# A change to a kernel

A Trainium2 kernel in raw Bass. Each change is traced through the code before it is run; then its result is given, and at the end why.

## The inputs

The reference program's inputs, by name, type and shape:

~~~text
x: float32 [16, 256, 512]
ctx_2048: float32 [16, 256, 512]
mask_1x1xSxS2_fc1: float32 [1, 1, 256, 256]
mask_Bx1xSxS2_ff1: float32 [16, 1, 256, 256]
L0_xattn_ln1_s: float32 [512]
L0_xattn_ln1_b: float32 [512]
L0_xattn_w_qkv: float32 [512, 1536]
L0_xattn_b_qkv: float32 [1536]
L0_xattn_w_ao: float32 [512, 512]
L0_xattn_b_ao: float32 [512]
L0_xattn_ln2_s: float32 [512]
L0_xattn_ln2_b: float32 [512]
L0_xattn_w_q: float32 [512, 512]
L0_xattn_b_q: float32 [512]
L0_xattn_w_kv: float32 [512, 1024]
L0_xattn_b_kv: float32 [1024]
L0_xattn_w_co: float32 [512, 512]
L0_xattn_b_co: float32 [512]
L0_xattn_ln3_s: float32 [512]
L0_xattn_ln3_b: float32 [512]
L0_xattn_w1: float32 [512, 2048]
L0_xattn_b1: float32 [2048]
L0_xattn_w2: float32 [2048, 512]
L0_xattn_b2: float32 [512]
L1_xattn_theta_w: float32 [128, 256]
L1_xattn_theta_b: float32 [128]
L1_xattn_phi_w: float32 [128, 256]
L1_xattn_phi_b: float32 [128]
L1_xattn_g_w: float32 [128, 256]
L1_xattn_g_b: float32 [128]
L1_xattn_w_w: float32 [256, 128]
L1_xattn_w_b: float32 [256]
L1_xattn_bn_gamma: float32 [256]
L1_xattn_bn_beta: float32 [256]
L1_xattn_bn_mean: float32 [256]
L1_xattn_bn_var: float32 [256]
~~~

## The kernel

This version passes the check below. Parts that the changes do not touch are left out, as marked.

~~~python
from contextlib import ExitStack
import numpy as np
import concourse.bass as bass
import concourse.mybir as mybir
F32 = mybir.dt.float32
F32R = mybir.dt.float32r
ALU = mybir.AluOpType
ACT = mybir.ActivationFunctionType
P = 128
B, S, H = 16, 256, 512
NH, HD = 16, 32
KT = H // P
# ... lines 13 to 20 left out
FT = FF // P
# ... lines 22 to 24 left out
DMA = 16
# ... lines 26 to 32 left out
def f32(ap):
    return ap.bitcast(F32)
def column(ap):
    return ap.rearrange("(t p) -> p t", p=P)
def across(ap):
    n = ap.shape[0]
    return ap.rearrange("(a n) -> a n", a=1).broadcast_to([P, n])
# ... lines 40 to 46 left out
        self.before, self.k, self.turn, self.per_turn = 0, 0, 0, 0
    def enter(self, turn, per_turn):
        assert per_turn % 2 == 0
        self.before, self.k, self.turn, self.per_turn = self.before + self.k, 0, turn, per_turn
    def leave(self, turns):
        assert self.k == self.per_turn
        self.before, self.k, self.turn = self.before + turns * self.per_turn, 0, 0
# ... lines 54 to 64 left out
    def sem(self, name):
        self.all_sems.append(self.stack.enter_context(self.nc.semaphore(f"{self.tag}_{name}")))
        return self.all_sems[-1]
# ... lines 68 to 84 left out
def nonlocal_phase(nc, a, m2t_dram, cb_dram):
    OC = S // P
    with ExitStack() as stack:
# ... lines 88 to 116 left out
        ld_c, made, pe_prep, po, fixed = (r.sem(n) for n in ("ld_c", "made", "pe_prep", "po", "fixed"))
# ... lines 118 to 134 left out
        def _(sp):
            def small_load(dst, src):
                sp.dma_start(dst, src, allow_slow_non_contiguous=True).then_inc(ld_c, DMA)
# ... lines 138 to 143 left out
            for k, n in enumerate(("bn_gamma", "bn_beta", "bn_mean", "bn_var", "w_b")):
                small_load(bn[:, k, :], column(a[n]))
            small_load(pg_bias[:, 0:CI], across(a["phi_b"]))
            small_load(pg_bias[:, CI:], across(a["g_b"]))
            sp.dma_start(theta_b[:, :], column(a["theta_b"]), allow_slow_non_contiguous=True).then_inc(ld_c, DMA)
# ... lines 149 to 168 left out
        def _(pool):
            make_identity(pool, ident, made)
            pool.memset(half[:, :], -0.5).then_inc(po, 1)
            pool.wait_ge(ld_c, CONSTS * DMA)
# ... lines 173 to 177 left out
        def _(pe):
            pe.wait_ge(made, 2)
            pe.wait_ge(ld_c, CONSTS * DMA)
# ... lines 181 to 237 left out
        def _(act):
            act.wait_ge(pe_prep, 1)
            act.activation(pg_h[:, :, :], big[:, 0:OC, 0:2 * CI], ACT.Copy).then_inc(wh_done, 1)
            def hi(b, par):
# ... lines 242 to 252 left out
            def step(b, par):
                if not (isinstance(b, int) and b == B - 1):
                    hi(b + 1, 1 - par)
                out(b - 1, 1 - par)
            hi(0, 0)
            hi(1, 1)
# ... lines 259 to 261 left out
        def _(dve):
# ... lines 263 to 270 left out
            link(dve.tensor_tensor(fix0[:, :], bn[:, 4, :], bn[:, 2, :], ALU.subtract))
# ... lines 272 to 277 left out
            dve.tensor_tensor(pg_l[:, :, :], big[:, 0:OC, 0:2 * CI], f32(pg_h[:, :, :]), ALU.subtract).then_inc(wl_done, 1)
            dve.wait_ge(pe_prep, 2)
            dve.tensor_copy(w_t[:, :], small[:, 0, 0:S]).then_inc(wt_done, 1)
            def lo(b, par):
                dve.wait_ge(split_h, b + 1)
                wait(dve, mm_pg, 2 * b - 2)
                dve.tensor_tensor(ctx_l[:, par, :, :], ctx[:, par, :, :], f32(ctx_h[:, par, :, :]), ALU.subtract)\
# ... lines 285 to 296 left out
            def step(b, par):
                if not (isinstance(b, int) and b == B - 1):
                    lo(b + 1, 1 - par)
                add_bias(b, par)
                bias(b - 1, 1 - par)
            lo(0, 0)
            lo(1, 1)
# ... lines 304 to 306 left out
def attention_phase(nc, tag, rows, context, mask, weights, biases, out_bias, ln_s, ln_b, out):
    cross = context is not None
    with ExitStack() as stack:
# ... lines 310 to 359 left out
        made, half_ok, ld_c = r.sem("made"), r.sem("half_ok"), r.sem("ld_c")
        ld_ln = r.sem("ld_ln")
# ... lines 362 to 364 left out
        w_hi, w_lo = r.sem("w_hi"), r.sem("w_lo")
# ... lines 366 to 382 left out
        n_consts = 3 + 1
# ... lines 384 to 408 left out
        if cross:
            BEFORE = [*E[:2], "split 1", "statistics", *E[2:], "normalise", "bias 1", *K_[:2], *X, "split 0", "bias 0",
                      Q[0], "split 2", "bias 2", "scores", "split 3", Q[1], "maxima", K_[2], Q[2], K_[3], Q[3], *V]
        else:
            BEFORE = ["statistics", "split 0", "normalise", *X, "bias 0", "split 1", Q[0], "bias 1", "split 2", K_[0],
                      "bias 2", "scores", "split 3", K_[1], Q[1], "maxima", Q[2], K_[2], Q[3], K_[3], *V]
# ... lines 415 to 422 left out
        def phase(eng, before, slot, after):
            units = Units()
            for step in BEFORE:
                if isinstance(step, tuple):
                    before["unit"]((step, units.take()))
                else:
                    name, *part = step.split()
# ... lines 430 to 445 left out
        def _(sp):
            def const(dst, src, sem=ld_c):
                sp.dma_start(dst, src, allow_slow_non_contiguous=True).then_inc(sem, DMA)
            def load_weights(c):
                raw, loaded, _ = raw_of(c)
                for t in range(KT):
                    if place[c] == 3:
                        sp.wait_ge(w_lo, t + 1)
# ... lines 454 to 475 left out
            const(lns[:, :], column(ln_s), ld_ln)
            const(lnb[:, :], column(ln_b), ld_ln)
# ... lines 478 to 482 left out
            for c in range(3):
                const(bias_in[:, c, :], column(biases[c]))
            const(o_bias[:, :], across(out_bias))
# ... lines 486 to 526 left out
        def _(pool):
            def normalise(blk):
                deviations(blk)
                wait_apart(pool, ln_rs, blk + 1)
                for t in range(TT):
                    pool.tensor_scalar(x[:, t, :], x[:, t, :], mv[:, t, 0:1], rstd[:, t:t + 1],
                                       ALU.subtract, ALU.mult).then_inc(ln_x, 1)
# ... lines 534 to 541 left out
            def addend(blk, b):
# ... lines 543 to 545 left out
                pool.tensor_tensor(ma[:, b, :, :], mk[:, b, :, :], whole(0), ALU.subtract).then_inc(m1_ok, 1)
# ... lines 547 to 555 left out
            pool.wait_ge(ld_c, n_consts * DMA)
# ... lines 557 to 575 left out
        def _(pe):
# ... lines 577 to 581 left out
            def fold_bias(c):
# ... lines 583 to 585 left out
                pe.wait_ge(ld_ln, 2 * DMA)
# ... lines 587 to 593 left out
            def steps_of(item, blk, first):
# ... lines 595 to 598 left out
                def transposes():
# ... lines 600 to 604 left out
                    src = x[:, n, :] if kind == "x" else e[:, n % 2, :]
                    for f in range(KT):
                        last = pe.transpose(o[:, f * P:(f + 1) * P], src[:, f * P:(f + 1) * P], ident[:, :])
# ... lines 608 to 614 left out
                def step(t):
                    if t == 0:
                        occupy(unit, bank, blk)
                        if first:
                            pe.wait_ge(w_lo, (place[part] + 1) * KT)
# ... lines 620 to 711 left out
        def _(act):
            def split_weights(c):
                raw, loaded, count = raw_of(c)
                if c == order[0]:
                    act.wait_ge(lns_ok, 1)
                for t in range(KT):
                    act.wait_ge(loaded[t], count)
                    act.activation(w_h[:, t, c * H:(c + 1) * H], raw[:, t, :], ACT.Copy,
                                   scale=factor(c, t)).then_inc(w_hi, 1)
            def read(item, blk, first):
# ... lines 722 to 726 left out
                if kind in "xe":
                    dst, sem = (xt_h, x_hi) if kind == "x" else (et_h, e_hi)
                    act.activation(dst[:, :, n * P:(n + 1) * P], o.rearrange("p (f c) -> p f c", f=KT), ACT.Copy)\
                       .then_inc(sem, 1)
                elif kind in "qk":
# ... lines 732 to 735 left out
                    dst, bias, sem = (q_h, bias_q, q_hi) if kind == "q" else (k_h, bias_sum[:, 1, :], k_hi)
                    act.activation(dst[:, n, :], o, ACT.Identity, bias=bias[:, n:n + 1]).then_inc(sem, 1)
# ... lines 738 to 761 left out
            before = {"unit": lambda item: read(item, -1, True), "split": split_weights}
# ... lines 763 to 780 left out
        def _(dve):
            def split_weights(c):
                raw = raw_of(c)[0]
                if c == order[0]:
                    dve.wait_ge(ld_ln, 2 * DMA)
                    dve.tensor_scalar(lns_q[:, :], lns[:, :], scale, None, ALU.mult).then_inc(lns_ok, 1)
                    dve.wait_ge(lns_ok, 1)
                for t in range(KT):
                    dve.wait_ge(w_hi, place[c] * KT + t + 1)
                    hi, lo = f32(w_h[:, t, c * H:(c + 1) * H]), w_l[:, t, c * H:(c + 1) * H]
                    if c < 3 and fold[c]:
                        dve.scalar_tensor_tensor(lo, raw[:, t, :], factor(c, t), hi, ALU.mult, ALU.subtract)\
                           .then_inc(w_lo, 1)
                    else:
                        dve.tensor_tensor(lo, raw[:, t, :], hi, ALU.subtract).then_inc(w_lo, 1)
            def biases_of(c):
                dve.wait_ge(ld_c, n_consts * DMA)
# ... lines 798 to 815 left out
            def read(item, blk):
# ... lines 817 to 822 left out
                if kind in "xe":
                    hi, lo, hi_ok, lo_ok = (xt_h, xt_l, x_hi, x_lo) if kind == "x" else (et_h, et_l, e_hi, e_lo)
                    rows_ = slice(n * P, (n + 1) * P)
                    dve.wait_ge(hi_ok, tb * TT + (n + 1))
                    dve.tensor_tensor(lo[:, :, rows_], o.rearrange("p (f c) -> p f c", f=KT), f32(hi[:, :, rows_]),
                                      ALU.subtract).then_inc(lo_ok, 1)
                elif kind in "qk":
                    hi, lo, bias, hi_ok, lo_ok = (q_h, q_l, bias_q, q_hi, q_lo) if kind == "q" else \
                        (k_h, k_l, bias_sum[:, 1, :], k_hi, k_lo)
                    dve.wait_ge(hi_ok, tb * KT + (n + 1))
                    dve.scalar_tensor_tensor(lo[:, n, :], o, bias[:, n:n + 1], f32(hi[:, n, :]), ALU.add, ALU.subtract)\
# ... lines 834 to 865 left out
            def weighed(blk, g, pv):
                b, f = g // KT, g % KT
                grp = blk * NG + g
                bank, count = pv
                dve.wait_ge(rt_ok, grp + 1)
                wait(dve, c_hi, grp)
                dve.tensor_tensor(cx[:, :], banks[:, bank, 0:S], rt[:, :], ALU.mult).then_inc(cx_ok, 1)
                dve.wait_ge(c_hi, grp + 1)
                cols = slice(b * S, (b + 1) * S)
                dve.scalar_tensor_tensor(ct_l[:, f, cols], cx[:, :], bias_sum[:, 2, f:f + 1], f32(ct_h[:, f, cols]),
                                         ALU.add, ALU.subtract).then_inc(c_lo, 1)
            def normalise():
                dve.wait_ge(ln_rs, 1)
                for t in range(TT):
                    dve.tensor_scalar(x[:, t, :], x[:, t, :], mv[:, t, 0:1], rstd[:, t:t + 1],
                                      ALU.subtract, ALU.mult).then_inc(ln_x, 1)
            def first_maxima():
                for j in range(HPG):
                    maxima(0, 0, j)
            before = {"statistics": lambda: statistics(0), "normalise": normalise, "unit": lambda item: read(item, -1),
                      "split": split_weights, "bias": biases_of, "scores": lambda: mask_scores(0, 0, True),
                      "maxima": first_maxima}
            def slot(blk, g, first, last, pre, pv, post):
                pb, pg = (blk, g - 1) if g else (blk - 1, NG - 1)
                if g == 1 and not last:
                    statistics(blk + 1)
                for item in pre:
                    read(item, blk)
                nb, ng = (blk, g + 1) if g + 1 < NG else (blk + 1, 0)
                more = g + 1 < NG or not last
                if more:
                    mask_scores(nb, ng, False)
                if pv is not None:
                    weighed(pb, pg, pv)
                inverses(blk, g)
                for j in range(HPG):
                    if more:
                        maxima(nb, ng, j)
                    for item in post[j * len(post) // HPG:(j + 1) * len(post) // HPG]:
                        read(item, blk)
            def after(pv, items):
                weighed(NB - 1, NG - 1, pv)
                for item in items:
                    read(item, NB)
            phase(dve, before, slot, after)
def mlp_phase(nc, rows, w1, b1, w2, b2, ln_s, ln_b, m2t_dram, cb_dram, out):
    with ExitStack() as stack:
        r = Room(nc, stack, "M")
        ident = r.sb("ident", [P, P])
        w1_h = r.sb("w1_h", [P, KT, FF], F32R)
        w1_l = r.sb("w1_l", [P, KT, FF], F32R)
        w2_h = r.sb("w2_h", [P, FT, H], F32R)
        w2_l = r.sb("w2_l", [P, FT, H], F32R)
        ln_scale = r.sb("ln_scale", [P, H])
        ln_shift = r.sb("ln_shift", [P, H])
        b1_col = r.sb("b1_col", [P, FT])
        b2_row = r.sb("b2_row", [P, H])
        half = r.sb("half", [P, TT])
        eps = r.sb("eps", [P, TT])
        x = r.sb("x", [P, TT, H])
        stats = r.sb("stats", [P, TT, 6])
        mv = r.sb("mv", [P, TT, 2])
        ve = r.sb("ve", [P, TT])
        rstd = r.sb("rstd", [P, TT])
        xt_h = r.sb("xt_h", [P, KT, TOK], F32R)
        xt_l = r.sb("xt_l", [P, KT, TOK], F32R)
        hf = r.sb("hf", [P, 2, TOK])
        h_h = r.sb("h_h", [P, 2, TOK], F32R)
        h_l = r.sb("h_l", [P, 2, TOK], F32R)
        t_sb = r.sb("t_sb", [P, TT, H])
        t_h = r.sb("t_h", [P, TPB, H], F32R)
        t_l = r.sb("t_l", [P, TPB, H], F32R)
        m2 = r.sb("m2", [P, TPB * S])
        m2_h = r.sb("m2_h", [P, TPB * S], F32R)
        m2_l = r.sb("m2_l", [P, TPB * S], F32R)
        cb = r.sb("cb", [P, BPB, TPB])
        y = r.sb("y", [P, 2, H])
        acc = r.ps("acc", [P, TT, 512])
        hb = r.ps("hb", [P, 2, 512])
        banks = r.ps("banks", [P, 2, 512])
        made, half_ok, ld_c = r.sem("made"), r.sem("half_ok"), r.sem("ld_c")
        ld_w, ld_x, ld_t, ld_m = r.sems("ld_w", 4), r.sems("ld_x", TT), r.sems("ld_t", TT), r.sem("ld_m")
        ld_b = r.sems("ld_b", BPB)
# ... lines 949 to 954 stand in the diff
        a_done, t_bias, t_ok = r.sem("a_done"), r.sem("t_bias"), r.sem("t_ok")
        t_hi, t_lo, m2_hi, m2_lo, y_ok = (r.sem(n) for n in ("t_hi", "t_lo", "m2_hi", "m2_lo", "y_ok"))
# ... lines 957 to 963 stand in the diff
        number = {c: n for n, c in enumerate(chunks)}
        def parts_of(c):
            m, t, quarter = c
            cols = slice(quarter * 512, (quarter + 1) * 512)
            return (w1_h[:, t, cols], w1_l[:, t, cols]) if m == 1 else (w2_h[:, t, :], w2_l[:, t, :])
        AT = {3: (0, 0), 4: (0, 1), 9: (1, 0), 10: (1, 1)}
        TURNS = [("x", t, 1) for t in range(TT)]
        def read_out(unit, blk):
            kind, n, rel = unit
            if kind == "x":
                return x_lo, (blk + rel) * TT + (n + 1)
            return y_ok, (blk + rel + 1) * TT + (n[0] * TPB + n[1] + 1)
        def phase(eng, before, slot, after):
            units = Units()
            before([(u, units.take()) for u in TURNS])
            def body(blk, first, last):
                for f in range(FT):
                    unit = (("p", AT[f], -1), units.take()) if f in AT and not first else None
                    turns = [(u, units.take()) for u in TURNS] if f == FT - 1 and not last else []
                    slot(blk, f, first, last, unit, turns)
            body(0, True, False)
            with eng.Fori(1, NB - 1) as i:
                units.enter(i - 1, len(AT) + TT)
                body(i, False, False)
            units.leave(NB - 2)
            body(NB - 1, False, True)
            after([(("p", AT[f], -1), units.take()) for f in sorted(AT)])
        @block.sync
        def _(sp):
            def load_chunk(n):
                m, t, quarter = chunks[n]
                if n >= 4:
                    sp.wait_ge(w_lo, n - 3)
                src = w1[t * P:(t + 1) * P, quarter * 512:(quarter + 1) * 512] if m == 1 else w2[t * P:(t + 1) * P, :]
                sp.dma_start(t_sb[:, n % 4, :], src).then_inc(ld_w[n % 4], DMA)
            def load_rows(blk, first):
                for t in range(TT):
                    if not first:
                        sp.wait_ge(x_lo, (blk - 1) * TT + (t + 1))
                    sp.dma_start(x[:, t, :], xd[blk * TT + t]).then_inc(ld_x[t], DMA)
            def load_t(blk, t):
                sp.dma_start(t_sb[:, t, :], xd[blk * TT + t]).then_inc(ld_t[t], DMA)
            def load_m2(blk, b):
                sp.wait_ge(m2_lo, blk * BPB + (b + 1))
                sp.dma_start(m2[:, :], m2t_dram[blk * BPB + b]).then_inc(ld_m, DMA)
                sp.wait_ge(y_ok, blk * TT + (b + 1) * TPB)
                sp.dma_start(cb[:, b, :], cb_dram[blk * BPB + b]).then_inc(ld_b[b], DMA)
            def store(blk, b, t):
                sp.wait_ge(y_ok, (blk + 1) * TT + (b * TPB + t + 1))
                sp.dma_start(yd[blk * TT + (b * TPB + t)], y[:, t, :]).then_inc(st_y[t], DMA)
# ... lines 1014 to 1023 stand in the diff
            sp.wait_ge(w_lo, len(chunks))
            for t in range(TT):
                load_t(0, t)
            def body(blk, last):
                if not last:
                    load_rows(blk + 1, False)
                load_m2(blk - 1, 0)
                load_m2(blk - 1, 1)
                for b in range(BPB):
                    for t in range(TPB):
                        store(blk - 1, b, t)
                    for t in range(TPB):
                        load_t(blk, b * TPB + t)
            with sp.Fori(1, NB - 1) as i:
                body(i, False)
            body(NB - 1, True)
            load_m2(NB - 1, 0)
            load_m2(NB - 1, 1)
            for b in range(BPB):
                for t in range(TPB):
                    store(NB - 1, b, t)
            for n in range(2):
                sp.wait_ge(st_y[n], DMA * (B * TPB // 2 + 1))
        @block.gpsimd
        def _(pool):
            def deviations(blk):
                pool.wait_ge(ln_mv, blk + 1)
                pool.tensor_tensor(ve[:, :], mv[:, :, 1], eps[:, :], ALU.add).then_inc(ln_ve, 1)
                pool.wait_ge(ln_ve, blk + 1)
                pool.tensor_tensor(rstd[:, :], ve[:, :], half[:, :], ALU.pow).then_inc(ln_rs, 1)
            def normalise(blk):
                deviations(blk)
                wait_apart(pool, ln_rs, blk + 1)
                for t in range(TT):
                    pool.tensor_scalar(x[:, t, :], x[:, t, :], mv[:, t, 0:1], rstd[:, t:t + 1],
                                       ALU.subtract, ALU.mult).then_inc(ln_n, 1)
                    pool.wait_ge(ln_n, (blk - 1) * TT + (t + 1))
                    pool.tensor_tensor(x[:, t, :], x[:, t, :], ln_scale[:, :], ALU.mult).then_inc(ln_g, 1)
                    pool.wait_ge(ln_g, (blk - 1) * TT + (t + 1))
                    pool.tensor_tensor(x[:, t, :], x[:, t, :], ln_shift[:, :], ALU.add).then_inc(ln_x, 1)
            def add_bias(blk):
                for t in range(TT):
                    pool.wait_ge(ld_t[t], (blk + 1) * DMA)
                    pool.tensor_tensor(t_sb[:, t, :], t_sb[:, t, :], b2_row[:, :], ALU.add).then_inc(t_bias, 1)
            make_identity(pool, ident, made)
            pool.memset(half[:, :], -0.5).then_inc(half_ok, 1)
# ... lines 1070 to 1075 stand in the diff
            with pool.Fori(1, NB - 1) as i:
                normalise(i + 1)
                add_bias(i)
            add_bias(NB - 1)
        @block.tensor
        def _(pe):
            in_bank = [None, None]
            def occupy(unit, bank, blk):
                if in_bank[bank] is not None:
                    wait(pe, *read_out(in_bank[bank], blk))
                in_bank[bank] = unit
            def older():
                for b in range(2):
                    if in_bank[b] is not None:
                        kind, n, rel = in_bank[b]
                        in_bank[b] = kind, n, rel - 1
            def turn(item, blk):
                unit, (bank, _) = item
                occupy(unit, bank, blk)
                n, tb = unit[1], blk + unit[2]
                pe.wait_ge(ln_x, tb * TT + (n + 1))
                for f in range(KT):
                    last = pe.transpose(banks[:, bank, f * P:(f + 1) * P], x[:, n, f * P:(f + 1) * P], ident[:, :])
                last.then_inc(done, 1)
            def hidden(blk, f, first):
                n = blk * FT + f
                if f == 0:
                    pe.wait_ge(x_lo, (blk + 1) * TT)
                if first and f % KT == 0:
                    pe.wait_ge(w_lo, number[(1, KT - 1, f // KT)] + 1)
                wait(pe, h_act, n - 1)
                cols = slice(f * P, (f + 1) * P)
                for t in range(KT):
                    last = product(pe, hb[:, f % 2, :], (w1_h[:, t, cols], w1_l[:, t, cols]),
                                   (xt_h[:, t, :], xt_l[:, t, :]), t == 0, t == KT - 1)
                last.then_inc(h_done, 1)
            def second(blk, f, first):
                if first:
                    pe.wait_ge(w_lo, number[(2, f, 0)] + 1)
                if f == 0:
                    wait(pe, t_ok, blk * TT)
                pe.wait_ge(h_lo, blk * FT + (f + 1))
                for t in range(TT):
                    rows_ = slice(t * P, (t + 1) * P)
                    last = product(pe, acc[:, t, :], (h_h[:, f % 2, rows_], h_l[:, f % 2, rows_]),
                                   (w2_h[:, f, :], w2_l[:, f, :]), f == 0, f == FT - 1)
                last.then_inc(a_done, 1)
            def last_product(item, blk):
                unit, (bank, _) = item
                b, o = unit[1]
                tb = blk + unit[2]
                occupy(unit, bank, blk)
                pe.wait_ge(t_lo, tb * BPB + (b + 1))
                pe.wait_ge(m2_lo, tb * BPB + (b + 2))
                for t in range(TPB):
                    cols = slice(t * S + o * P, t * S + (o + 1) * P)
                    last = product(pe, banks[:, bank, :], (m2_h[:, cols], m2_l[:, cols]), (t_h[:, t, :], t_l[:, t, :]),
                                   t == 0, t == TPB - 1)
                last.then_inc(done, 1)
            def before(items):
                pe.wait_ge(made, 2)
                for item in items:
                    turn(item, -1)
                older()
            def slot(blk, f, first, last, unit, turns):
                if f == 0 and not first:
                    older()
                hidden(blk, f, first)
                for item in turns[:2]:
                    turn(item, blk)
                if f:
                    second(blk, f - 1, first)
                if unit:
                    last_product(unit, blk)
                if f == FT - 1:
                    for item in turns[2:]:
                        turn(item, blk)
                    second(blk, f, first)
            def after(items):
                older()
                for item in items:
                    last_product(item, NB)
            phase(pe, before, slot, after)
        def split_of_t(blk, b):
            return t_sb[:, b * TPB:(b + 1) * TPB, :], t_h[:, :, :], t_l[:, :, :], blk * BPB + (b + 1)
        @block.scalar
        def _(act):
            def split_weights(c):
                n = number[c]
                act.wait_ge(ld_w[n % 4], (n // 4 + 1) * DMA)
                act.activation(parts_of(c)[0], t_sb[:, n % 4, :], ACT.Copy).then_inc(w_hi, 1)
            def turned(item, blk):
                (kind, n, rel), (bank, count) = item
                act.wait_ge(done, count)
                act.activation(xt_h[:, :, n * P:(n + 1) * P], banks[:, bank, :].rearrange("p (f c) -> p f c", f=KT),
                               ACT.Copy).then_inc(x_hi, 1)
            def split_t(blk, b):
                whole, hi, _, n = split_of_t(blk, b)
                act.wait_ge(t_ok, blk * TT + (b + 1) * TPB)
                act.wait_ge(y_ok, (blk + 1) * TT + b * TPB)
                act.activation(hi, whole, ACT.Copy).then_inc(t_hi, 1)
                act.wait_ge(ld_m, n * DMA)
                act.activation(m2_h[:, :], m2[:, :], ACT.Copy).then_inc(m2_hi, 1)
            def before(items):
                for c in first_chunks:
                    split_weights(c)
                for item in items:
                    turned(item, -1)
                act.wait_ge(ld_c, n_consts * DMA)
            def slot(blk, f, first, last, unit, turns):
                if first:
                    for c in slot_chunks[f]:
                        split_weights(c)
                n = blk * FT + f
                act.wait_ge(h_done, n + 1)
                wait(act, h_lo, n - 1)
                act.activation(hf[:, f % 2, :], hb[:, f % 2, :], ACT.Gelu_apprx_tanh, bias=b1_col[:, f:f + 1])\
                   .then_inc(h_act, 1)
                if not first and f in (0, 5):
                    split_t(blk - 1, f // 5)
                for item in turns:
                    turned(item, blk)
            def after(items):
                split_t(NB - 1, 0)
                split_t(NB - 1, 1)
            phase(act, before, slot, after)
        @block.vector
        def _(dve):
            def split_weights(c):
                n = number[c]
                hi, lo = parts_of(c)
                dve.wait_ge(w_hi, n + 1)
                dve.tensor_tensor(lo, t_sb[:, n % 4, :], f32(hi), ALU.subtract).then_inc(w_lo, 1)
            def statistics(blk):
                for t in range(TT):
                    dve.wait_ge(ld_x[t], (blk + 1) * DMA)
                    last = dve.bn_stats(stats[:, t, :], x[:, t, :])
                last.then_inc(ln_st, 1)
                wait_apart(dve, ln_st, blk + 1)
                for t in range(TT):
                    last = dve.bn_aggr(mv[:, t, :], stats[:, t, :])
                last.then_inc(ln_mv, 1)
            def turned(item, blk):
                (kind, n, rel), (bank, count) = item
                rows_ = slice(n * P, (n + 1) * P)
                dve.wait_ge(x_hi, (blk + rel) * TT + (n + 1))
                dve.tensor_tensor(xt_l[:, :, rows_], banks[:, bank, :].rearrange("p (f c) -> p f c", f=KT),
                                  f32(xt_h[:, :, rows_]), ALU.subtract).then_inc(x_lo, 1)
            def split_t(blk, b):
                whole, hi, lo, n = split_of_t(blk, b)
                dve.wait_ge(t_hi, n)
                dve.tensor_tensor(lo, whole, f32(hi), ALU.subtract).then_inc(t_lo, 1)
                dve.wait_ge(m2_hi, n)
                dve.tensor_tensor(m2_l[:, :], m2[:, :], f32(m2_h[:, :]), ALU.subtract).then_inc(m2_lo, 1)
            def last_out(item, blk):
                (kind, (b, o), rel), (bank, count) = item
                tb = blk + rel
                dve.wait_ge(done, count)
                dve.wait_ge(ld_b[b], (tb + 1) * DMA)
                dve.wait_ge(st_y[o], (tb * BPB + (b + 1)) * DMA)
                dve.scalar_tensor_tensor(y[:, o, :], banks[:, bank, :], cb[:, b, o:o + 1], t_sb[:, b * TPB + o, :],
                                         ALU.add, ALU.add).then_inc(y_ok, 1)
            def before(items):
# ... lines 1239 to 1247 stand in the diff
                                             ALU.subtract, ALU.mult).then_inc(x_g, 1)
                for t in range(TT):
                    dve.wait_ge(x_g, t + 1)
                    dve.scalar_tensor_tensor(x[:, t, :], x[:, t, :], rstd[:, t:t + 1], ln_shift[:, :],
                                             ALU.mult, ALU.add).then_inc(ln_x, 1)
                for item in items:
                    turned(item, -1)
                statistics(1)
            def slot(blk, f, first, last, unit, turns):
                if first:
                    for c in slot_chunks[f]:
                        split_weights(c)
                n = blk * FT + f
                dve.wait_ge(h_act, n + 1)
                if not (first and f < 2):
                    dve.wait_ge(a_done, n - 1)
                dve.tensor_copy(h_h[:, f % 2, :], hf[:, f % 2, :]).then_inc(h_hi, 1)
                dve.wait_ge(h_hi, n + 1)
                dve.tensor_tensor(h_l[:, f % 2, :], hf[:, f % 2, :], f32(h_h[:, f % 2, :]), ALU.subtract)\
                   .then_inc(h_lo, 1)
                if f == 1 and not first and not last:
                    statistics(blk + 1)
                if not first and f in (0, 5):
                    split_t(blk - 1, f // 5)
                if unit:
                    last_out(unit, blk)
                for item in turns:
                    turned(item, blk)
                if f == FT - 1:
                    dve.wait_ge(a_done, n + 1)
                    for t in range(TT):
                        dve.wait_ge(t_bias, blk * TT + (t + 1))
                        dve.tensor_tensor(t_sb[:, t, :], acc[:, t, :], t_sb[:, t, :], ALU.add).then_inc(t_ok, 1)
            def after(items):
                split_t(NB - 1, 0)
                for item in items[:2]:
                    last_out(item, NB)
                split_t(NB - 1, 1)
                for item in items[2:]:
                    last_out(item, NB)
            phase(dve, before, slot, after)
def decoder_layer_and_nonlocal(nc, a, out):
    m2t = nc.dram_tensor("m2t", [B, P, TPB * S], F32, kind="Internal").ap()
    cb = nc.dram_tensor("cb", [B, P, TPB], F32, kind="Internal").ap()
    x1 = nc.dram_tensor("x1", [B, S, H], F32, kind="Internal").ap()
    x2 = nc.dram_tensor("x2", [B, S, H], F32, kind="Internal").ap()
    nl = {k[len("L1_xattn_"):]: v for k, v in a.items() if k.startswith("L1_xattn_")}
    d = {k[len("L0_xattn_"):]: v for k, v in a.items() if k.startswith("L0_xattn_")}
    context = a["ctx_2048"]
    nonlocal_phase(nc, {**nl, "ctx": context}, m2t, cb)
    attention_phase(nc, "S", a["x"], None, a["mask_1x1xSxS2_fc1"],
                    [d["w_qkv"][:, c * H:(c + 1) * H] for c in range(3)] + [d["w_ao"]],
                    [d["b_qkv"][c * H:(c + 1) * H] for c in range(3)], d["b_ao"], d["ln1_s"], d["ln1_b"], x1)
    attention_phase(nc, "X", x1, context, a["mask_Bx1xSxS2_ff1"],
                    [d["w_q"], d["w_kv"][:, 0:H], d["w_kv"][:, H:2 * H], d["w_co"]],
                    [d["b_q"], d["b_kv"][0:H], d["b_kv"][H:2 * H]], d["b_co"], d["ln2_s"], d["ln2_b"], x2)
    mlp_phase(nc, x2, d["w1"], d["b1"], d["w2"], d["b2"], d["ln3_s"], d["ln3_b"], m2t, cb, out)
def kernel(**inputs):
    import concourse.bacc as bacc
    from concourse.bass_utils import run_bass_kernel_spmd
    nc = bacc.Bacc("TRN2", target_bir_lowering=False, num_devices=1)
    arrays, aps = {}, {}
    for name, value in inputs.items():
        arrays[name] = np.ascontiguousarray(value)
        aps[name] = nc.dram_tensor(name, arrays[name].shape, mybir.dt.from_np(arrays[name].dtype),
                                   kind="ExternalInput").ap()
    out = nc.dram_tensor("out", [B, S, H], F32, kind="ExternalOutput").ap()
    decoder_layer_and_nonlocal(nc, aps, out)
    return run_bass_kernel_spmd(nc, [arrays], core_ids=[0]).results[0]["out"]
~~~

## The check

Each version is built for the chip and then run in the instruction-level simulator with its race detector on. The run must end, and the outputs must be finite and agree with the reference within bounds. A version can fail by a data race, a semaphore race, a deadlock, NaN or inf, wrong values, a read of memory that it has not written, or a refusal by the build. The simulator fills memory that was never written with NaN and refuses most reads of bytes that still belong to an earlier tile.

## Change 1, to the kernel above

~~~diff
--- before.py
+++ after.py
@@ -949,6 +949,7 @@
         st_y = r.sems("st_y", 2)
         w_hi, w_lo = r.sem("w_hi"), r.sem("w_lo")
         ln_st, ln_mv, ln_ve, ln_rs, ln_n, ln_g, ln_x = (r.sem(f"ln_{n}") for n in ("st", "mv", "ve", "rs", "n", "g", "x"))
+        ld_ln = r.sem("ld_ln")
         x_g = r.sem("x_g")
         done, x_hi, x_lo = r.sem("done"), r.sem("x_hi"), r.sem("x_lo")
         h_done, h_act, h_hi, h_lo = (r.sem(n) for n in ("h_done", "h_act", "h_hi", "h_lo"))
@@ -957,7 +958,7 @@
         block = r.block()
         xd = rows.rearrange("b (t p) n -> (b t) p n", p=P)
         yd = out.rearrange("b (t p) n -> (b t) p n", p=P)
-        n_consts = 4
+        n_consts = 2
         first_chunks = [(1, t, 0) for t in range(KT)]
         slot_chunks = [[(2, f, 0)] + ([(1, f % KT, f // KT + 1)] if f // KT + 1 < KT else []) for f in range(FT)]
         chunks = first_chunks + [c for s in slot_chunks for c in s]
@@ -1014,10 +1015,12 @@
             for n in range(2):
                 sp.sem_inc(st_y[n], DMA)
             load_rows(0, True)
-            for dst, src in ((ln_scale, across(ln_s)), (ln_shift, across(ln_b)), (b1_col, column(b1)), (b2_row, across(b2))):
-                sp.dma_start(dst[:, :], src, allow_slow_non_contiguous=True).then_inc(ld_c, DMA)
+            for dst, src in ((ln_scale, across(ln_s)), (ln_shift, across(ln_b))):
+                sp.dma_start(dst[:, :], src).then_inc(ld_ln, DMA)
             for n in range(4):
                 load_chunk(n)
+            for dst, src in ((b1_col, column(b1)), (b2_row, across(b2))):
+                sp.dma_start(dst[:, :], src, allow_slow_non_contiguous=True).then_inc(ld_c, DMA)
             load_rows(1, False)
             for n in range(4, len(chunks)):
                 load_chunk(n)
@@ -1070,6 +1073,11 @@
             pool.memset(eps[:, :], EPS).then_inc(half_ok, 1)
             pool.wait_ge(half_ok, 2)
             deviations(0)
+            for n in range(len(first_chunks)):
+                hi, lo = parts_of(chunks[n])
+                pool.wait_ge(w_hi, n + 1)
+                pool.tensor_tensor(lo, t_sb[:, n, :], f32(hi), ALU.subtract).then_inc(w_lo, 1)
+            pool.wait_ge(ld_ln, 2 * DMA)
             pool.wait_ge(ld_c, n_consts * DMA)
             normalise(1)
             add_bias(0)
@@ -1239,9 +1247,7 @@
                 dve.sem_inc(y_ok, TT)
                 dve.sem_inc(m2_lo, 1)
                 statistics(0)
-                for c in first_chunks:
-                    split_weights(c)
-                dve.wait_ge(ld_c, n_consts * DMA)
+                dve.wait_ge(ld_ln, 2 * DMA)
                 dve.wait_ge(ln_rs, 1)
                 for t in range(TT):
                     dve.scalar_tensor_tensor(x[:, t, :], x[:, t, :], mv[:, t, 0:1], ln_scale[:, :],
~~~

### Trace

1. The diff, hunk by hunk.
 - Hunk 1 adds the semaphore `ld_ln` to the MLP phase.
 - Hunk 2 lowers `n_consts` from 4 to 2.
 - Hunk 3 (SP): `ln_scale` and `ln_shift` now count on `ld_ln` and lose the slow-DMA flag. `b1_col` and `b2_row` stay on `ld_c` but go after `load_chunk(0..3)`.
 - Hunk 4 (Pool): a new loop subtracts for the first chunks, reading `t_sb[:, n, :]` and `hi`, writing `lo`, waiting on `w_hi`, incrementing `w_lo`. A wait on `ld_ln` follows.
 - Hunk 5 (DVE): `split_weights` over `first_chunks` and the `ld_c` wait go; a wait `ld_ln >= 32` comes.

2. Constant counts. `ld_ln` gets two DMAs of 16, so 32, and both waiters ask `2 * DMA` = 32. `ld_c` gets two DMAs, so 32, and ACT and Pool ask `n_consts * DMA` = 32. Full totals are asked everywhere, so no partial count is trusted. Readers: DVE reads `ln_scale` and `ln_shift` after `ld_ln`. Pool reads them in `normalise(1)` after its own `ld_ln` wait. `b2_row` is read in `add_bias` after Pool's `ld_c` wait, and `b1_col` by the Gelu after ACT's `ld_c` wait at the end of `before`. Every constant has its writer waited for.

3. Is the unflagged DMA legal? `across` builds `[P, n]` with a repeated row and a unit step along n. Its last dimension is contiguous, unlike `column`, which steps by P and keeps the flag. The row loads of `xd` carry no flag either and are contiguous likewise. No refusal is visible.

4. Is the Pool operation legal? `t_sb`, `w1_h` and `w1_l` come from `r.sb`, so no operand is in PSUM, which the Trainium skill's PSUM page closes to GpSimd. The operation is the same two-input subtract DVE did, on `[128, 512]`, and `lo` keeps its F32R type. Each Pool iteration touches another `n`, so no iteration reads what a previous one wrote.

5. Can the start deadlock? SP issues `load_rows(0)`, the two LN loads, chunks 0 to 3, two constants, then `load_rows(1, False)`, which waits for `x_lo` 1..TT. `x_lo` needs DVE `turned`, hence `x_hi` from ACT, PE transposes and `ln_x`. `ln_x` needs `ld_ln` and `ln_rs >= 1`. Pool runs `deviations(0)` before its new loop, and `ln_mv` comes from `statistics(0)`. ACT splits chunks 0..3 first, needing only loads already issued. Pool's new loop needs `w_hi` 1..4 from those splits. Pool's `ld_c` wait needs loads placed before `load_rows(1)`. No cycle appears; the chain runs through.

6. Total of `w_lo`. `slot_chunks` holds 16 `(2, f, 0)` entries plus 12 of the first matrix for FT = 16, KT = 4: 28, with 4 first chunks making 32. Pool gives 4 and DVE 28, so `sp.wait_ge(w_lo, len(chunks))` is reachable. The total agrees; the order of the increments is a separate question.

7. Who increments `w_lo`, in which order? Previously DVE made all increments in program order, so value v meant chunks 0..v-1. Now Pool makes increments for n = 0..3 and DVE for n = 4..31. Is Pool's n = 3 ordered before DVE's n = 4? DVE's path to chunk 4: `before` (statistics, `ld_ln`, `ln_rs`, `x_g`, `turned`, `statistics(1)`), then `slot(0, 0)` whose first act is `split_weights` of `slot_chunks[0]`, with `dve.wait_ge(w_hi, 5)`. No `w_lo` wait stands there, and the `h_act` wait comes after the split.

8. What stands behind `w_hi >= 5`? ACT's `split_weights` of chunk 4 waits `ld_w[0] >= 32`, the second load into slot 0. SP issues that after `sp.wait_ge(w_lo, 4 - 3)`, that is `w_lo >= 1`. At that moment only Pool can have incremented, so Pool's n = 0 is ordered before DVE's chunk 4. Pool's n = 1, 2, 3 are not reached by this chain: `w_hi >= 4` merely allows Pool to begin n = 3.

9. Could another edge supply the order? `ln_rs >= 1` comes from `deviations(0)`, before Pool's loop. `x_hi`, `x_lo` and `ld_x` run through ACT, PE, DVE and SP. `ln_rs >= 2` and Pool's `ln_x` come after the loop, but DVE does not wait on them before chunk 4; `statistics(1)` waits only on `ld_x`. PE's `hidden(0, 0)` waits `w_lo >= 4`, yet DVE's chunk 4 does not wait for `hidden`. The architecture page of the Trainium skill states that engines run in parallel and synchronise only through semaphores, so no order is left.

10. Consequence by numbers. Say Pool has done n = 0 only, and DVE does chunk 4: `w_lo` = 2. SP's wait for chunk 5, `w_lo >= 2`, passes, and `t_sb[:, 1, :]` is overwritten while Pool's n = 1 has yet to read it. Likewise PE's `w_lo >= 4` for `number[(1, 3, 0)] + 1` can be met by three Pool increments and DVE's, with `w1_l[:, 3, 0:512]` unwritten. So waits at 2, 3 and 4 can be met by different increments.

11. Later values. At `w_lo >= 5` and above, PE's waits can likewise be filled by DVE's later chunks while Pool lags. At 32 the total is exact, so `load_t(0, t)` is safe. In `add_bias(0)` Pool touches `t_sb` after its own subtracts and `ld_t`.

12. Weighing. Space, legality, constants and liveness close. On usual timing Pool is probably done long before chunk 4 has loaded behind `load_rows(1)`, so the values may well be right; but the unordered increments exist on every schedule, and the race detector judges order. The shared `w_lo` is the fault; the data races on `t_sb` and `w1_l` follow from it. The forecast is a semaphore race on `w_lo`.

Verdict before the run: it fails with a semaphore race (chance of passing: 7 in 100).

### Result

The version failed with a semaphore race.

~~~text
SemaphoreRace: DVE (I-13091) increments semaphore 107:M_w_lo from 4 to 5 and is not ordered after PE (I-11198)'s wait for it >= 4, which can be met by Pool (I-11065) (incremented it to 2), Pool (I-11067) (incremented it to 3), Pool (I-11069) (incremented it to 4) and also by Pool (I-11065) (incremented it to 2), Pool (I-11067) (incremented it to 3) and this update: on hardware the wait may pass after either.
~~~

## Trying a fix

Steps 7 to 9 found this. DVE's 4 to 5 on `M_w_lo` is chunk 4; PE's wait for 4 is that in `hidden`; Pool's increments to 2, 3 and 4 are chunks 1 to 3. DVE must wait for Pool's fourth before its first, which orders all later ones.

~~~diff
--- before.py
+++ after.py
@@ -1260,4 +1260,5 @@
                     turned(item, -1)
                 statistics(1)
+                dve.wait_ge(w_lo, len(first_chunks))
             def slot(blk, f, first, last, unit, turns):
                 if first:
~~~

Only Pool can bring `w_lo` to 4, so each DVE increment now follows the four that earlier waits count. SP's refills of `t_sb` and PE's reads of `w1_l` are then safe too. The new wait could deadlock, but Pool's loop needs only `statistics(0)`, the first four loads and ACT's splits, none of them behind it. `w_lo` still totals 32. A fault hidden behind this one remains the chief risk. Chance of passing: 91 in 100.

The patched version passed the check.

The run confirms that with DVE's new wait the reported race is gone and no other fault shows; the patched version was not run on a chip. The patch cures the fault and keeps every hunk of the change. It gives up any overlap of DVE's chunk 4 with Pool's chunks 1 to 3. The wait could also stand in `slot`, ahead of the first `split_weights(c)`.

## Why change 1 failed

The rule that decides the case is the message's own: a wait must not be open to being met by different, unordered increments. An increment that a wait did not count is safe when it is ordered after that wait, or after the increments that the wait counted. Before the change DVE made every `w_lo` increment in program order, so a value named its chunks.

A chip is exposed too. The architecture page of the Trainium skill states that engines synchronise only through semaphores. If Pool lags, PE may read `w1_l[:, 3, 0:512]` unwritten, or SP may overwrite `t_sb` before Pool reads it (not run).

The trace in hindsight. The forecast was right. Steps 7 to 9 decided it and hold: of Pool's increments, only the first is ordered before DVE's chunk 4. Step 10 named the same alternative for PE's wait at 4. Step 9's remark that `statistics(1)` waits only on `ld_x` leaves out `wait_apart(dve, ln_st, blk + 1)`; DVE itself increments `ln_st`, so that wait brings no order with Pool.

Step 6's "FT = 16" rests on the left-out definition of `FF`; its total of 32 plays no part in the fault.

The result settles that the unordered increments are reported. The data races of step 10 on `t_sb` and `w1_l` were not reported. The patched version closes them, since no DVE increment can now stand in for one of Pool's.

To carry over. When part of a loop moves to another engine and both keep incrementing one counting semaphore, check each `wait_ge` on it: an increment that the wait does not count is safe when it is ordered after that wait, or after the increments that it counts. Ordering all of one engine's increments before the other's first, as the patch does, is one way to get this.
